# A change to a kernel

A Trainium2 kernel in Tile for eight cores. Each change is traced through the code before it is run; then its result is given, and at the end why.

## The inputs

From the reference program:

~~~python
kernel_name = 'mk_adj_ffn_d1_adj_r2_f22177'
~~~

The reference program's inputs, by name, type and shape, before any split over the cores:

~~~text
x: bfloat16 [2048, 256]
adj: bfloat16 [2048, 2048]
L0_gnn_W_sa: bfloat16 [256, 256]
L0_gnn_a_sa: bfloat16 [1, 512]
L0_gnn_W_gcnb: bfloat16 [256, 256]
L0_gnn_b_gcnb: bfloat16 [256]
L0_gnn_Wa: bfloat16 [1, 512]
L0_gnn_ba: bfloat16 [1]
L0_gnn_Wb: bfloat16 [1, 512]
L0_gnn_bb: bfloat16 [1]
L0_ffn_ln1_g: bfloat16 [256]
L0_ffn_ln1_b: bfloat16 [256]
L0_ffn_ln2_g: bfloat16 [256]
L0_ffn_ln2_b: bfloat16 [256]
L0_ffn_wq: bfloat16 [256, 256]
L0_ffn_bq: bfloat16 [256]
L0_ffn_wk: bfloat16 [256, 256]
L0_ffn_bk: bfloat16 [256]
L0_ffn_wv: bfloat16 [256, 256]
L0_ffn_bv: bfloat16 [256]
L0_ffn_wo: bfloat16 [256, 256]
L0_ffn_bo: bfloat16 [256]
L0_ffn_router_w: bfloat16 [256, 8]
L0_ffn_router_b: bfloat16 [8]
L0_ffn_w1: bfloat16 [8, 256, 1024]
L0_ffn_b1: bfloat16 [8, 1024]
L0_ffn_w2: bfloat16 [8, 1024, 256]
L0_ffn_b2: bfloat16 [8, 256]
~~~

## The kernel

This version passes the check below. Parts that the changes do not touch are left out, as marked.

~~~python
import numpy as np
import concourse.bass as bass
import ml_dtypes
from concourse import mybir
F32 = mybir.dt.float32
F16 = mybir.dt.float16
BF = mybir.dt.bfloat16
U32 = mybir.dt.uint32
ALU = mybir.AluOpType
AF = mybir.ActivationFunctionType
AX = mybir.AxisListType
G8 = [list(range(8))]
EPS = 1e-5
CAP = 410.0
def input_shard_spec():
    s8 = ("core_a", "core_b", "hbm")
    return {"x": (s8, None), "adj": (s8, None)}
def kernel(tc, ins, outs):
    nc = tc.nc
    out = outs[0]
    V, S, T, P, Y = nc.vector, nc.scalar, nc.tensor, nc.gpsimd, nc.sync
    I = {k.replace("L0_gnn_", "").replace("L0_ffn_", ""): v for k, v in ins.items()}
# ... lines 23 to 31 left out
    with tc.sbuf_pool(name="const", bufs=1) as cp, tc.sbuf_pool(name="work", bufs=1) as wp:
        def sb(shape, dt, name, pool=cp):
            return pool.tile(shape, dt, name=name)
        ET = mybir.EngineType
# ... lines 36 to 46 left out
        S.dma_start(out=identb[:], in_=identb_d[:, :])
# ... lines 48 to 50 left out
        S.dma_start(out=asa[:], in_=I["a_sa"].rearrange("o (r d) -> (o r) d", r=2))
# ... lines 52 to 57 left out
        for r, nm in enumerate(["Wa", "Wb"]):
# ... lines 59 to 68 left out
        for r, nm in enumerate(["ln1_g", "ln1_b", "ln2_g", "ln2_b", "bv"]):
            Y.dma_start(out=vecB[r:r + 1, :], in_=row(nm))
        bpr = sb([1, 2, 256], BF, "bpr")
        for m, nm in enumerate(["bq", "bk"]):
            Y.dma_start(out=bpr[:, m, :], in_=row(nm))
        wqkv = sb([128, 3, 2, 256], BF, "wqkv")
        for m, nm in enumerate(["wq", "wk", "wv"]):
            Y.dma_start(out=wqkv[:, m, :, :], in_=I[nm].rearrange("(k p) d -> p k d", p=128))
        wov = sb([128, 2, 256], BF, "wov")
        Y.dma_start(out=wov[:], in_=I["wo"].rearrange("(k p) o -> p k o", p=128))
        boB = sb([128, 256], BF, "boB")
        Y.dma_start(out=boB[:], in_=row("bo").broadcast_to([128, 256]))
        i2 = sb([128, 64], F32, "i2")
        Y.dma_start(out=i2[:], in_=i2_d[:, :])
        nhalf = sb([128, 4], F32, "nhalf")
        P.memset(nhalf[:], -0.5)
        c1 = tc.collective(replica_groups=G8, shared_outs=[sall[:], xnall[:]], sems=3)
        cc = c1.__enter__()
        ones16 = sb([128, 512], F16, "ones16")
        V.memset(ones16[:], 1.0)
        warm = sb([128, 4], F32, "warm")
        S.activation(warm[:], nhalf[:], AF.Exp)
        qk = sb([128, 2, 2048], F16, "qk")
        vaug = sb([128, 16, 64], F16, "vaug")
        def rstd(dst, var, eps, n):
            ve = wp.tile([128, n], F32, name="ve", tag="ve%d" % n, bufs=2)
            V.tensor_scalar(ve[:], var, eps, None, ALU.add)
            P.tensor_tensor(dst, ve[:], nhalf[:, 0:n], ALU.pow)
        def stats1(src, mv, t, name):
            st = wp.tile([128, 6], F32, name=name + "_st", tag="bst", bufs=2)
            V.bn_stats(st[:], src)
            V.bn_aggr(mv[:, t, :], st[:])
        with tc.psum_pool(name="ps1", bufs=1) as pp:
            def warm_pe(n):
                dm = pp.tile([128, 512], F32, name="dm", tag="zp", bufs=1)
                for _ in range(n):
                    T.matmul(dm[:], lhsT=ones16[:, 0:128], rhs=ones16[:], start=True, stop=True)
            warm_pe(7)
            V.memset(vaug[:], 1.0)
            mv0 = sb([128, 2, 2], F32, "mv0")
            for t in range(2):
# ... lines 110 to 112 left out
            wt = pp.tile([128, 2, 256], BF, name="wt", tag="tp", bufs=2)
# ... lines 114 to 116 left out
            WsT = sb([128, 2, 256], BF, "WsT")
            S.copy(WsT[:], wt[:])
            cola = sb([128, 2, 2], F16, "cola")
            tv = pp.tile([128, 2, 2], BF, name="tv", tag="tp", bufs=2)
# ... lines 121 to 123 left out
            vps = pp.tile([128, 2, 2], F32, name="vps", tag="misc", bufs=1)
# ... lines 125 to 128 left out
            for t in range(2):
                V.tensor_scalar(xn[:, t, :], xs[:, t, :], mv0[:, t, 0:1], r0[:, t:t + 1], ALU.subtract, ALU.mult)
            xh = sb([128, 2, 256], F32, "xh")
            v1r = sb([128, 2, 128], F16, "v1r")
            v2c = sb([128, 2, 2], F16, "v2c")
            V.tensor_copy(v2c[:], vps[:])
            for k in range(2):
                V.tensor_copy(v1r[:, k, :], vps[:, k, 0:1].broadcast_to([128, 128]))
            xnT = sb([128, 2, 256], F16, "xnT")
            tp = pp.tile([128, 2, 2, 128], F16, name="tpx", tag="tp", bufs=2)
            for t in range(2):
                for k in range(2):
                    T.transpose(tp[:, k, t, :], xn[:, t, k * 128:(k + 1) * 128], ident16[:])
            S.copy(xnT[:], tp[:].rearrange("p k t i -> p k (t i)"))
            srp = pp.tile([128, 2, 2], F32, name="srp", tag="misc", bufs=1)
            for t in range(2):
                for k in range(2):
                    T.matmul(srp[:, t, :], lhsT=xnT[:, k, t * 128:(t + 1) * 128], rhs=v2c[:, k, :], start=(k == 0), stop=(k == 1))
            slb = pp.tile([128, 256], F32, name="slb", tag="slb", bufs=1)
            for k in range(2):
                T.matmul(slb[:], lhsT=v1r[:, k, :], rhs=xnT[:, k, :], start=(k == 0), stop=(k == 1))
            V.tensor_scalar(sown[:, :, 0], srp[:, :, 1], -1.0, None, ALU.mult)
            S.activation(sown[:, :, 1], sown[:, :, 0], AF.Exp, scale=0.01)
            V.tensor_scalar(xh[:], xs[:], 0.5, None, ALU.add)
            epsl = sb([128, 2], F32, "epsl")
            S.activation(epsl[:], srp[:, :, 0], AF.Exp, scale=0.01)
            if True:
                n0 = cc.remote_dma_broadcast_einops(xnall[:, :, 0, :], xn[:, 0, :], remote_sem=cc.sems[0], repeat="R p f -> S p R f")
                n1 = cc.remote_dma_broadcast_einops(xnall[:, :, 1, :], xn[:, 1, :], remote_sem=cc.sems[1], repeat="R p f -> S p R f")
                n2 = cc.remote_dma_broadcast_einops(sall[:].rearrange("p r a b -> p r (a b)"), sown[:].rearrange("p a b -> p (a b)"), remote_sem=cc.sems[2], repeat="R p f -> S p R f")
                cc.wait_inc(cc.sems[0], n0, acquire=[xnall[:, :, 0, :]])
                cc.wait_inc(cc.sems[1], n1, acquire=[xnall[:, :, 1, :]])
                cc.wait_inc(cc.sems[2], n2, acquire=[sall[:]])
            c1.__exit__(None, None, None)
            P.memset(qk[32:64, :, :], 0.0)
            P.memset(qk[64:128, :, :], 0.0)
            P.memset(qk[32:33, 1, :], 1.0)
            c2 = tc.collective(replica_groups=G8, shared_outs=[qk[0:32, :, :], vaug[:, :, 0:32]], sems=3)
            cc = c2.__enter__()
            adjT = sb([128, 16, 256], BF, "adjT", gp)
            msk = sb([128, 16, 256], BF, "msk", gp)
            for g in range(4):
                tpa = pp.tile([128, 4, 256], BF, name="tpa", tag="tp", bufs=2)
                for jj in range(4):
                    for t in range(2):
                        j = g * 4 + jj
                        T.transpose(tpa[:, jj, t * 128:(t + 1) * 128], adj[:, t, j * 128:(j + 1) * 128], identb[:])
                if g < 3:
                    warm_pe(1)
                (V.tensor_copy if g % 2 else S.copy)(adjT[:, g * 4:(g + 1) * 4, :], tpa[:])
            for g in range(4):
                V.tensor_scalar(msk[:, g * 4:(g + 1) * 4, :], adjT[:, g * 4:(g + 1) * 4, :], 0.0, None, ALU.not_equal)
            colsA = sb([128, 2, 4], F16, "colsA")
            tva = pp.tile([128, 2, 4], BF, name="tva", tag="misc", bufs=1)
# ... lines 183 to 186 left out
            TT = sb([128, 2, 256], F16, "TT")
            tps = pp.tile([128, 2, 256], F32, name="tps", tag="tps", bufs=1)
            for k in range(2):
                for n, j in enumerate(order):
                    T.matmul(tps[:, k, :], lhsT=xnall[:, j // 2, j % 2, k * 128:(k + 1) * 128], rhs=adjT[:, j, :], start=(n == 0), stop=(n == 15))
            eT = sb([128, 16, 256], BF, "eT", gp)
            UT = sb([128, 2, 256], BF, "UT")
            ups = [pp.tile([128, 256], F32, name="ups%d" % k, tag="ups%d" % k, bufs=1) for k in range(2)]
            sme = [pp.tile([128, 4], F32, name="sme%d" % t, tag="tp", bufs=2) for t in range(2)]
            for j in range(16):
                if j % 2 == 0:
                    ea = gp.tile([128, 2, 256], BF, name="ea", tag="ea", bufs=3)
                S.activation(ea[:, j % 2, :], slb[:], AF.Exp, scale=-0.99, bias=sall[:, j // 2, j % 2, 0:1])
                V.tensor_scalar(ea[:, j % 2, :], ea[:, j % 2, :], sall[:, j // 2, j % 2, 1:2], None, ALU.min)
                if j % 2:
                    V.tensor_tensor(eT[:, j - 1:j + 1, :], ea[:], msk[:, j - 1:j + 1, :], ALU.mult)
                    for i in (j - 1, j):
                        for k in range(2):
                            T.matmul(ups[k][:], lhsT=xnall[:, i // 2, i % 2, k * 128:(k + 1) * 128], rhs=eT[:, i, :], start=(i == 0), stop=(i == 15))
                        for t in range(2):
                            T.matmul(sme[t][:, 0:1], lhsT=eT[:, i, t * 128:(t + 1) * 128], rhs=ones16[:, 0:1], start=(i == 0), stop=(i == 15))
                if j == 11:
                    S.copy(TT[:], tps[:])
                if j == 13:
                    sup = pp.tile([128, 2, 2], F32, name="sup", tag="misc", bufs=1)
                    for t in range(2):
                        for k in range(2):
                            T.matmul(sup[:, t, :], lhsT=TT[:, k, t * 128:(t + 1) * 128], rhs=colsA[:, k, 0:4:2], start=(k == 0), stop=False)
                        for k in range(2):
                            T.matmul(sup[:, t, :], lhsT=xnT[:, k, t * 128:(t + 1) * 128], rhs=colsA[:, k, 1:4:2], start=False, stop=(k == 1))
                    gps = pp.tile([128, 2, 256], F32, name="gps", tag="zp", bufs=1)
                    for t in range(2):
                        T.matmul(gps[:, t, :], lhsT=ones16[:, 0:128], rhs=bgz[:], start=True, stop=False)
                        for k in range(2):
                            T.matmul(gps[:, t, :], lhsT=TT[:, k, t * 128:(t + 1) * 128], rhs=W_g[:, k, :], start=False, stop=(k == 1))
                    gate = sb([128, 2, 2], F32, "gate")
                    gl = sb([128, 2, 2], F32, "gl")
                    V.tensor_tensor(gl[:], sup[:], bab[:].rearrange("p (o c) -> p o c", o=1).broadcast_to([128, 2, 2]), ALU.add)
            S.activation(gate[:], gl[:], AF.Tanh, scale=0.5)
            V.tensor_scalar(gate[:], gate[:], 0.5, 0.5, ALU.mult, ALU.add)
            t0 = sb([128, 2, 256], F32, "t0")
            sums = sb([128, 2], F32, "sums")
            x2 = sb([128, 2, 256], F32, "x2")
            mv1 = sb([128, 2, 2], F32, "mv1")
# ... lines 231 to 234 left out
            bvr = sb([128, 2, 128], BF, "bvr")
            S.activation(t0[:, 0, :], gps[:, 0, :], AF.Copy, scale=gate[:, 0, 1:2])
            S.copy(UT[:, 0, :], ups[0][:])
            V.tensor_copy(UT[:, 1, :], ups[1][:])
            xab = pp.tile([128, 2, 256], F32, name="xab", tag="tps", bufs=1)
# ... lines 240 to 244 left out
            tvb = pp.tile([128, 2, 10], BF, name="tvb", tag="tp", bufs=2)
            for k in range(2):
                T.transpose(tvb[:, k, 0:5], vecB[0:5, k * 128:(k + 1) * 128], identb[0:5, 0:5])
            bps = pp.tile([128, 2, 2], F32, name="bps", tag="misc", bufs=1)
            for m in range(2):
                for b in range(2):
                    T.matmul(bps[:, b, m:m + 1], lhsT=bpr[:, m, b:256:2], rhs=ones16[0:1, 0:1], start=True, stop=True)
            for t in range(2):
                V.scalar_tensor_tensor(sums[:, t:t + 1], epsl[:, t:t + 1], 1e-5, sme[t][:, 0:1], ALU.mult, ALU.add)
            V.reciprocal(sums[:], sums[:])
            V.tensor_tensor(gate[:, :, 0], gate[:, :, 0], sums[:], ALU.mult)
            S.activation(t0[:, 1, :], gps[:, 1, :], AF.Copy, scale=gate[:, 1, 1:2])
            t1s, ths = [], []
            for t in range(2):
                t1 = wp.tile([128, 256], F32, name="t1", tag="t1", bufs=2)
                th = wp.tile([128, 256], F32, name="th", tag="th", bufs=2)
# ... lines 261 to 271 left out
            tph = [pp.tile([128, 2, 128], F16, name="tph%d" % k, tag="tp", bufs=2) for k in range(2)]
            for t in range(2):
                V.tensor_scalar(hn[:, t, :], x2[:, t, :], mv1[:, t, 0:1], rr[:, t, 0:1], ALU.subtract, ALU.mult)
                for k in range(2):
                    T.transpose(tph[k][:, t, :], hn[:, t, k * 128:(k + 1) * 128], ident16[:])
            V.tensor_scalar(hT[:, 0, :], tph[0][:].rearrange("p t i -> p (t i)"), cols[:, 0, 0:1], cols[:, 0, 1:2], ALU.mult, ALU.add)
            S.activation(hT[:, 1, :], tph[1][:].rearrange("p t i -> p (t i)"), AF.Identity, scale=cols[:, 1, 0:1], bias=cols[:, 1, 1:2])
            cbB = sb([128, 256], F32, "cbB")
            qkT = sb([128, 2, 2, 256], F16, "qkT")
            vown = sb([128, 2, 256], F16, "vown")
            if True:
                ns = []
                for i, m in enumerate((1, 0)):
                    for b in range(2):
                        qp = pp.tile([128, 256], F32, name="qp", tag=("zp", "tps", "ups0", "ups1")[2 * i + b], bufs=1)
                        for k in range(2):
                            T.matmul(qp[:], lhsT=wqkv[:, m, k, b:256:2], rhs=hT[:, k, :], start=(k == 0), stop=(k == 1))
                        if b:
                            S.activation(qkT[:, b, m, :], qp[:], AF.Identity, bias=bperm[:, b, m:m + 1])
                        else:
                            V.tensor_scalar(qkT[:, b, m, :], qp[:], bperm[:, b, m:m + 1], None, ALU.add)
                    ns.append(cc.remote_dma_broadcast_einops(qk[0:32, m, :].rearrange("p (r t) -> p r t", r=8), qkT[:, :, m, :], remote_sem=cc.sems[i], rearrange="R (S a) b t -> S (a b) R t"))
                for t in range(2):
                    vp = pp.tile([128, 256], F32, name="vp", tag=("slb", "misc")[t], bufs=1)
                    for k in range(2):
                        T.matmul(vp[:], lhsT=hT[:, k, t * 128:(t + 1) * 128], rhs=wqkv[:, 2, k, :], start=(k == 0), stop=(k == 1))
                    (V.tensor_copy if t else S.copy)(vown[:, t, :], vp[:])
                ns.append(cc.remote_dma_broadcast_einops(vaug[:, :, 0:32].rearrange("p (r t) d -> p r t d", r=8), vown[:], remote_sem=cc.sems[2], rearrange="R p t (S d) -> S p R t d"))
                cc.wait_inc(cc.sems[0], ns[0], acquire=[qk[0:32, 1, :]])
                cc.wait_inc(cc.sems[1], ns[1], acquire=[qk[0:32, 0, :]])
                cc.wait_inc(cc.sems[2], ns[2], acquire=[vaug[:, :, 0:32]])
            c2.__exit__(None, None, None)
            ctxn = sb([128, 16, 32], F16, "ctxn")
            ctxall = sb([128, 2, 8, 32], F16, "ctxall")
            c3 = tc.collective(replica_groups=G8, shared_outs=[ctxall[:]], sems=1)
            cc = c3.__enter__()
            for k in range(2):
                S.activation(bvr[:, k, :], cols[:, k, 4:5].broadcast_to([128, 128]), AF.Copy)
            cbp = pp.tile([128, 256], F32, name="cbp", tag="tp", bufs=2)
            for k in range(2):
                T.matmul(cbp[:], lhsT=bvr[:, k, :], rhs=wov[:, k, :], start=(k == 0), stop=(k == 1))
            rstd(rr[:, :, 1], mv1[:, :, 1], EPS, 2)
            V.tensor_tensor(cbB[:], cbp[:], boB[:], ALU.add)
            for t in range(2):
                V.tensor_scalar(y[:, t, :], x2[:, t, :], mv1[:, t, 0:1], rr[:, t, 1:2], ALU.subtract, ALU.mult)
            warm_pe(4)
        gpc.__exit__(None, None, None)
        wtc = tc.sbuf_pool(name="wts", bufs=1)
        wt_p = wtc.__enter__()
        gate_t = sb([1, 8], F16, "gate_t")
        Y.dma_start(out=gate_t[:], in_=vaug[0:1, 15, 0:8])
        rw = sb([128, 2, 8], BF, "rw")
        Y.dma_start(out=rw[:], in_=I["router_w"].rearrange("(k p) e -> p k e", p=128))
        rbB = sb([128, 8], BF, "rbB")
        Y.dma_start(out=rbB[:], in_=row("router_b").broadcast_to([128, 8]))
        tri16 = sb([128, 128], F16, "tri16")
        Y.dma_start(out=tri16[:], in_=tri_d[:, :])
        pid = nc.sync.partition_id()
        ltm = sb([8, 128], F16, "ltm")
        Y.dma_start(out=ltm[:], in_=lt_d[bass.ds(pid, 1), :, :].rearrange("o r p -> (o r) p"))
        b1r = sb([64, 128], BF, "b1r")
        Y.dma_start(out=b1r[:], in_=I["b1"].rearrange("e (b f) -> (e b) f", f=128))
# ... lines 334 to 340 left out
        iota8 = sb([128, 8], F32, "iota8")
        P.iota(iota8[:], [[1, 8]], base=0, channel_multiplier=0, allow_small_or_imprecise_dtypes=True)
        iota18 = sb([128, 8], F32, "iota18")
        P.iota(iota18[:], [[1, 8]], base=1, channel_multiplier=0, allow_small_or_imprecise_dtypes=True)
        iota3 = sb([128, 3, 8], F32, "iota3")
        P.iota(iota3[:], [[1, 3], [0, 8]], base=0, channel_multiplier=0, allow_small_or_imprecise_dtypes=True)
        lims = sb([128, 8, 3], F32, "lims")
        P.iota(lims[:], [[0, 8], [64, 3]], base=64, channel_multiplier=0, allow_small_or_imprecise_dtypes=True)
        iotac = sb([128, 6], F32, "iotac")
        P.iota(iotac[:], [[128, 6]], base=0, channel_multiplier=1, allow_small_or_imprecise_dtypes=True)
        iotas = sb([128, 704], F16, "iotas")
        P.iota(iotas[:], [[1, 704]], base=0, channel_multiplier=0, allow_small_or_imprecise_dtypes=True)
        ysb = sb([128, 6, 256], BF, "ysb")
        apc = tc.sbuf_pool(name="att", bufs=1)
        ap = apc.__enter__()
        SC = 1.0 / float(np.sqrt(32.0))
        with tc.psum_pool(name="ps3", bufs=1) as pp:
            units = [(qc, kt) for qc in range(4) for kt in range(16)]
            groups = [units[0:1]] + [units[i:i + 3] for i in range(1, 64, 3)]
            ctxp = {}
            rcall = sb([128, 16, 1], F32, "rcall")
            cm = sb([128, 80], F16, "cm")
            V.memset(cm[:], 0.0)
            def sample(qc):
                smp = pp.tile([128, 4, 128], F32, name="smp", tag="ctx1", bufs=1)
                for q in range(4):
                    for hf in range(2):
                        a = qc * 512 + q * 128 + hf * 64
                        T.matmul(smp[hf * 64:hf * 64 + 64, q, :], lhsT=qk[:, 0, a:a + 64], rhs=qk[:, 1, 0:2048:16], start=True, stop=True)
                V.tensor_reduce(cm[:, 32 + qc * 4:36 + qc * 4], smp[:], AX.X, ALU.max, negate=True)
            def shift(qc):
                crow = pp.tile([128, 512], F32, name="crow", tag="ctx1", bufs=1)
                for q in range(4):
                    T.matmul(crow[0:64, q * 128:(q + 1) * 128], lhsT=cm[:, qc * 4 + q:qc * 4 + q + 64], rhs=ident16[:], start=True, stop=True)
                (V.tensor_copy if qc else S.copy)(qk[32:33, 0, qc * 512:(qc + 1) * 512], crow[32:33, :])
            def pv(grp, pt):
                for u, (qc, kt) in enumerate(grp):
                    if kt == 0:
                        ctxp[qc] = pp.tile([128, 512], F32, name="ctxp", tag="ctx%d" % (qc % 2), bufs=1)
                    hf = (kt % 2) * 64
                    T.matmul(ctxp[qc][hf:hf + 64, :], lhsT=vaug[:, kt, :], rhs=pt[:, u, :], start=(kt < 2), stop=(kt > 13))
                    if kt == 15:
                        cs = ap.tile([128, 512], F32, name="cs", tag="cs", bufs=2)
                        if qc < 3:
                            V.tensor_copy(cs[:], ctxp[qc][:])
                        else:
                            S.copy(cs[:], ctxp[qc][:])
                        late.append(finish(qc, cs))
            def finish(qc, cs):
                tq = pp.tile([128, 4, 64], F32, name="tq", tag="ctx%d" % (qc % 2), bufs=1)
                for q in range(4):
                    for hf in range(2):
                        a = q * 128 + hf * 64
                        T.matmul(tq[hf * 64:hf * 64 + 64, q, :], lhsT=cs[:, a:a + 64], rhs=i2[:], start=True, stop=True)
                    if qc < 3 and q < 3:
                        yield
                rc = rcall[:, qc * 4:qc * 4 + 4, :]
                V.reciprocal(rc, tq[:, :, 32:33])
                V.tensor_tensor(ctxn[:, qc * 4:qc * 4 + 4, :], tq[:, :, 0:32], rc.broadcast_to([128, 4, 32]), ALU.mult)
            late = []
            sample(0)
            shift(0)
            todo = {1: lambda: sample(1), 2: lambda: shift(1), 3: lambda: sample(2), 4: lambda: shift(2), 5: lambda: sample(3), 6: lambda: shift(3), 10: lambda: V.tensor_tensor(y[:], y[:], cbB[:].rearrange("p (o d) -> p o d", o=1).broadcast_to([128, 2, 256]), ALU.add)}
            def attend(todo):
                pend = []
                for gi, grp in enumerate(groups):
                    n = len(grp)
                    sp = pp.tile([128, 3, 512], F32, name="sp", tag="sp", bufs=2)
                    for u, (qc, kt) in enumerate(grp):
                        for hf in range(2):
                            T.matmul(sp[hf * 64:(hf + 1) * 64, u, :], lhsT=qk[:, 1, kt * 128 + hf * 64:kt * 128 + hf * 64 + 64], rhs=qk[:, 0, qc * 512:(qc + 1) * 512], start=True, stop=True)
                    pt = ap.tile([128, 3, 512], BF, name="pt", tag="pt", bufs=5)
                    S.activation(pt[:, 0:n, :], sp[:, 0:n, :], AF.Exp, scale=SC)
                    pend.append((grp, pt))
                    if len(pend) > 2:
                        pv(*pend.pop(0))
                    if late and next(late[0], 1):
                        late.pop(0)
                    if gi in todo:
                        todo[gi]()
                while pend:
                    pv(*pend.pop(0))
                while late:
                    for _ in late.pop(0):
                        pass
            attend(todo)
            okm = sb([128, 16], F16, "okm")
            bad = sb([1, 1], mybir.dt.int32, "bad")
            V.tensor_scalar(okm[:], rcall[:].rearrange("p a o -> p (a o)"), 1e-30, None, ALU.is_gt)
            fl = pp.tile([1, 16], F32, name="fl", tag="ctx1", bufs=1)
            T.matmul(fl[:], lhsT=ones16[:, 0:1], rhs=okm[:], start=True, stop=True)
            V.tensor_reduce(bad[:], fl[:], AX.X, ALU.min)
            _, (unsafe,) = nc.values_load_multi_w_load_instructions(bad[0:1, 0:1], engines=[ET.PE, ET.Activation, ET.DVE, ET.Pool, ET.SP], min_val=0, max_val=128)
            with tc.If(unsafe < 128, preferred_fallthrough_block=False):
                with tc.For_i(0, 4) as ci:
                    qs = ap.tile([128, 512], F16, name="qs", tag="qs", bufs=1)
                    V.tensor_copy(qs[:], qk[:, 0, bass.ds(ci * 512, 512)])
                    mx = ap.tile([128, 4, 2], F32, name="mx", tag="mx", bufs=1)
                    for q in range(4):
                        for hf in range(2):
                            sm = pp.tile([128, 3, 512], F32, name="sm", tag="sp", bufs=2)
                            for u in range(2):
                                T.matmul(sm[:, u, :], lhsT=qs[0:32, q * 128:(q + 1) * 128], rhs=qk[0:32, 1, hf * 1024 + u * 512:hf * 1024 + u * 512 + 512], start=True, stop=True)
                            V.tensor_reduce(mx[:, q, hf:hf + 1], sm[:, 0:2, :].rearrange("p a b -> p (a b)"), AX.X, ALU.max)
                    V.tensor_reduce(cm[:, 32:36], mx[:], AX.X, ALU.max, negate=True)
                    crow = pp.tile([128, 512], F32, name="crow2", tag="ctx1", bufs=1)
                    for q in range(4):
                        T.matmul(crow[0:64, q * 128:(q + 1) * 128], lhsT=cm[:, q:q + 64], rhs=ident16[:], start=True, stop=True)
                    V.tensor_copy(qs[32:33, :], crow[32:33, :])
                    cx = pp.tile([64, 512], F32, name="cx", tag="ctx0", bufs=1)
                    for g in range(8):
                        sp = pp.tile([128, 3, 512], F32, name="sp2", tag="sp", bufs=2)
                        for u in range(2):
                            kt = 2 * g + u
                            T.matmul(sp[:, u, :], lhsT=qk[:, 1, kt * 128:kt * 128 + 128], rhs=qs[:], start=True, stop=True)
                        pt = ap.tile([128, 3, 512], BF, name="pt2", tag="pt", bufs=5)
                        S.activation(pt[:, 0:2, :], sp[:, 0:2, :], AF.Exp, scale=SC)
                        for u in range(2):
                            kt = 2 * g + u
                            T.matmul(cx[:], lhsT=vaug[:, kt, :], rhs=pt[:, u, :], start=(kt == 0), stop=(kt == 15))
                    cs = ap.tile([64, 512], F32, name="cs2", tag="cs2", bufs=1)
                    V.tensor_copy(cs[:], cx[:])
                    tq = pp.tile([128, 4, 64], F32, name="tq2", tag="ctx1", bufs=1)
                    for q in range(4):
                        T.matmul(tq[:, q, :], lhsT=cs[:, q * 128:(q + 1) * 128], rhs=i2[0:64, :], start=True, stop=True)
                    rc2 = ap.tile([128, 4, 1], F32, name="rc2", tag="rc2", bufs=1)
                    V.reciprocal(rc2[:], tq[:, :, 32:33])
                    V.tensor_tensor(ctxn[:, bass.ds(ci * 4, 4), :], tq[:, :, 0:32], rc2[:].broadcast_to([128, 4, 32]), ALU.mult)
        if True:
            n = cc.remote_dma_broadcast_einops(ctxall[:], ctxn[:], remote_sem=cc.sems[0], rearrange="R p (S t) d -> S p t R d")
            cc.wait_inc(cc.sems[0], n, acquire=[ctxall[:]])
        c3.__exit__(None, None, None)
        apc.__exit__(None, None, None)
        z = sb([128, 2, 256], F32, "z")
        base = sb([128, 2, 256], F32, "base")
# ... lines 476 to 485 left out
        NW = 11
        NS = NW * 64
        with tc.psum_pool(name="ps4", bufs=1) as pp:
            c4 = tc.collective(replica_groups=G8, shared_outs=[cntall[:]], sems=1)
            cc = c4.__enter__()
            b1p = pp.tile([128, 64], BF, name="b1p", tag="hp", bufs=2)
# ... lines 492 to 494 left out
            for t in range(2):
                ctp = pp.tile([128, 2, 128], F16, name="ctp", tag="small", bufs=2)
                for k in range(2):
                    T.transpose(ctp[:, k, :], ctxall[:, t, k * 4:(k + 1) * 4, :].rearrange("p r d -> p (r d)"), ident16[:])
                (S.copy if t else V.tensor_copy)(ctT[:, :, t * 128:(t + 1) * 128], ctp[:])
            S.activation(warm[:], nhalf[:], AF.Gelu)
            for t in range(2):
                op = pp.tile([128, 256], F32, name="op", tag="acc%d" % t, bufs=1)
                for k in range(2):
                    T.matmul(op[:], lhsT=ctT[:, k, t * 128:(t + 1) * 128], rhs=wov[:, k, :], start=(k == 0), stop=(k == 1))
                V.tensor_tensor(z[:, t, :], op[:], y[:, t, :], ALU.add)
                stats1(z[:, t, :], mv2, t, "ln2")
                rstd(r2[:, t:t + 1], mv2[:, t, 1:2], EPS, 1)
            for t in range(2):
                V.tensor_scalar(zn[:, t, :], z[:, t, :], mv2[:, t, 0:1], r2[:, t:t + 1], ALU.subtract, ALU.mult)
            tpz = [pp.tile([128, 2, 128], F16, name="tpz%d" % k, tag="small", bufs=2) for k in range(2)]
            for t in range(2):
                for k in range(2):
                    T.transpose(tpz[k][:, t, :], zn[:, t, k * 128:(k + 1) * 128], ident16[:])
            flat = lambda a: a.rearrange("p t i -> p (t i)")
            V.tensor_scalar(h2T[:, 0, :], flat(tpz[0][:]), cols[:, 0, 2:3], cols[:, 0, 3:4], ALU.mult, ALU.add)
            S.activation(h2T[:, 1, :], flat(tpz[1][:]), AF.Identity, scale=cols[:, 1, 2:3], bias=cols[:, 1, 3:4])
            lgp = pp.tile([128, 2, 8], F32, name="lgp", tag="small", bufs=2)
            mask = sb([128, 2, 8], F16, "mask")
# ... lines 519 to 522 left out
            m1 = sb([128, 2, 8], F32, "m1")
            bc = lambda a, n=2: a.rearrange("p (o e) -> p o e", o=1).broadcast_to([128, n, 8])
            for t in range(2):
                for k in range(2):
                    T.matmul(lgp[:, t, :], lhsT=h2T[:, k, t * 128:(t + 1) * 128], rhs=rw[:, k, :], start=(k == 0), stop=(k == 1))
            V.tensor_tensor(lg[:], lgp[:], bc(rbB[:]), ALU.add)
            for t in range(2):
                V.max(m8[:, t, :], lg[:, t, :])
            for t in range(2):
                V.max_index(i8[:, t, :], m8[:, t, :], lg[:, t, :])
            V.tensor_copy(i8f[:], i8[:, :, 0:2])
            V.tensor_tensor(m1[:], bc(iota8[:]), i8f[:, :, 0:1].broadcast_to([128, 2, 8]), ALU.is_equal)
            V.tensor_tensor(m8[:], bc(iota8[:]), i8f[:, :, 1:2].broadcast_to([128, 2, 8]), ALU.is_equal)
            V.tensor_tensor(mask[:], m1[:], m8[:], ALU.add)
            cnt = pp.tile([128, 8], F32, name="cnt", tag="small", bufs=2)
            for t in range(2):
                T.matmul(cnt[:], lhsT=ones16[:, 0:128], rhs=mask[:, t, :], start=(t == 0), stop=(t == 1))
            V.tensor_copy(cnts[:], cnt[:])
            n = cc.remote_dma_broadcast_einops(cntall[:], cnts[0:1, :], remote_sem=cc.sems[0], repeat="R p e -> S (R p) e")
            cc.wait_inc(cc.sems[0], n, acquire=[cntall[:]])
            c4.__exit__(None, None, None)
            c5 = tc.collective(replica_groups=G8, shared_outs=[finall[:]], sems=2)
            cc = c5.__enter__()
            def ranks(nm, m, before=None):
                rk = pp.tile([128, 2, 8], F32, name=nm, tag="small", bufs=2)
                last = before is None
                for t in range(2):
                    if t:
                        T.matmul(rk[:, 1, :], lhsT=ones16[:, 0:128], rhs=m[:, 0, :], start=True, stop=False)
                    T.matmul(rk[:, t, :], lhsT=tri16[:], rhs=m[:, t, :], start=(t == 0), stop=last)
                    if not last:
                        T.matmul(rk[:, t, :], lhsT=before[:], rhs=cntall[:], start=False, stop=True)
                return rk
# ... lines 556 to 559 left out
            dm = pp.tile([128, 512], F32, name="dm2", tag="yp", bufs=2)
# ... lines 561 to 570 left out
            num = pp.tile([128, 8], F32, name="num", tag="small", bufs=2)
# ... lines 572 to 588 left out
            sel = sb([128, 2, 2], F32, "sel")
            V.tensor_reduce(sel[:], pr[:], AX.X, ALU.add)
            slot = sb([128, 2], F32, "slot")
# ... lines 592 to 611 left out
            def compact(c0, c1):
                for k in range(2):
                    cps = pp.tile([128, 256], F32, name="cps", tag="yp", bufs=2)
                    for t in range(2):
                        T.matmul(cps[:, 0:c1 - c0], lhsT=zn[:, t, k * 128:(k + 1) * 128], rhs=perm[:, t, c0:c1], start=(t == 0), stop=(t == 1))
                    if k:
                        S.activation(h2c[:, k, c0:c1], cps[:, 0:c1 - c0], AF.Identity, scale=cols[:, k, 2:3], bias=cols[:, k, 3:4])
                    else:
                        V.tensor_scalar(h2c[:, k, c0:c1], cps[:, 0:c1 - c0], cols[:, k, 2:3], cols[:, k, 3:4], ALU.mult, ALU.add)
# ... lines 621 to 628 left out
            def hwin(w):
                w1w = w1[:, w, :, :] if w < 8 else wd1[:, w - 8, :, :]
                b1w = b1c[:, w, :] if w < 8 else bd1[:, w - 8, :]
                hp = pp.tile([128, 8, 64], F32, name="hp", tag="hp", bufs=2)
                for fb in range(8):
                    for k in range(2):
                        T.matmul(hp[:, fb, :], lhsT=w1w[:, k, fb * 128:(fb + 1) * 128], rhs=h2c[:, k, w * 64:(w + 1) * 64], start=(k == 0), stop=(k == 1))
                hs = wp.tile([128, 8, 64], F16, name="hs", tag="hs", bufs=3)
                V.tensor_tensor(hs[:], hp[:], b1w.rearrange("p (f o) -> p f o", o=1).broadcast_to([128, 8, 64]), ALU.add)
                gt = wp.tile([128, 8, 64], F16, name="gt", tag="gt", bufs=4)
                S.activation(gt[:], hs[:], AF.Gelu)
                gts[w] = gt
            def ywin(i):
                ws = [w for w in (2 * i, 2 * i + 1) if w < NW]
                yp = pp.tile([128, 256], F32, name="yp", tag="yp", bufs=2)
                for fb in range(8):
                    for w in ws:
                        hf = (w % 2) * 64
                        w2w = w2[:, w, fb, :] if w < 8 else wd2[:, w - 8, fb, :]
                        T.matmul(yp[hf:hf + 64, :], lhsT=gts[w][:, fb, :], rhs=w2w, start=(fb == 0), stop=(fb == 7))
                m = 64 * len(ws)
                S.copy(ysb[0:m, i, :], yp[0:m, :])
            accp = [pp.tile([128, 256], F32, name="accp%d" % t, tag="acc%d" % t, bufs=1) for t in range(2)]
            def unperm(i):
                for t in range(2):
                    T.matmul(accp[t][:], lhsT=permT[:, i, t * 128:(t + 1) * 128], rhs=ysb[:, i, :], start=False, stop=(i == 5))
# ... lines 655 to 661 left out
            rowp = pp.tile([128, 256], F32, name="rowp", tag="small", bufs=2)
# ... lines 663 to 669 left out
            ohp = pp.tile([8, 2, 128], F16, name="ohp", tag="small", bufs=2)
# ... lines 671 to 716 left out
~~~

## The check

Each version is built for the chip and then run in the instruction-level simulator with its race detector on. The run must end, and the outputs must be finite and agree with the reference within bounds. A version can fail by a data race, a semaphore race, a deadlock, NaN or inf, wrong values, a read of memory that it has not written, or a refusal by the build. The simulator fills memory that was never written with NaN and refuses most reads of bytes that still belong to an earlier tile. Tile gives a tile its slot at its first write; tiles of one tag take their slots in the order in which the code first writes them, while other ready work may be reordered; a deadlock over slots is found when the kernel is built.

## Change 1, to the kernel above

~~~diff
--- before.py
+++ after.py
@@ -160,9 +160,9 @@
                 cc.wait_inc(cc.sems[1], n1, acquire=[xnall[:, :, 1, :]])
                 cc.wait_inc(cc.sems[2], n2, acquire=[sall[:]])
             c1.__exit__(None, None, None)
-            P.memset(qk[32:64, :, :], 0.0)
-            P.memset(qk[64:128, :, :], 0.0)
+            P.memset(qk[32:33, 0, :], 0.0)
             P.memset(qk[32:33, 1, :], 1.0)
+            P.memset(qk[96:97, 1, :], 1.0)
             c2 = tc.collective(replica_groups=G8, shared_outs=[qk[0:32, :, :], vaug[:, :, 0:32]], sems=3)
             cc = c2.__enter__()
             adjT = sb([128, 16, 256], BF, "adjT", gp)
@@ -358,83 +358,103 @@
             units = [(qc, kt) for qc in range(4) for kt in range(16)]
             groups = [units[0:1]] + [units[i:i + 3] for i in range(1, 64, 3)]
             ctxp = {}
-            rcall = sb([128, 16, 1], F32, "rcall")
             cm = sb([128, 80], F16, "cm")
             V.memset(cm[:], 0.0)
+            sums = sb([128, 4], F32, "sums")
             def sample(qc):
-                smp = pp.tile([128, 4, 128], F32, name="smp", tag="ctx1", bufs=1)
+                smp = pp.tile([128, 4, 128], F32, name="smp", tag="ctxa", bufs=1)
                 for q in range(4):
                     for hf in range(2):
                         a = qc * 512 + q * 128 + hf * 64
-                        T.matmul(smp[hf * 64:hf * 64 + 64, q, :], lhsT=qk[:, 0, a:a + 64], rhs=qk[:, 1, 0:2048:16], start=True, stop=True)
+                        T.matmul(smp[hf * 64:hf * 64 + 64, q, :], lhsT=qk[0:33, 0, a:a + 64], rhs=qk[0:33, 1, 0:2048:16], start=True, stop=True)
                 V.tensor_reduce(cm[:, 32 + qc * 4:36 + qc * 4], smp[:], AX.X, ALU.max, negate=True)
             def shift(qc):
-                crow = pp.tile([128, 512], F32, name="crow", tag="ctx1", bufs=1)
+                crow = pp.tile([128, 512], F32, name="crow", tag="ctxb", bufs=1)
                 for q in range(4):
                     T.matmul(crow[0:64, q * 128:(q + 1) * 128], lhsT=cm[:, qc * 4 + q:qc * 4 + q + 64], rhs=ident16[:], start=True, stop=True)
-                (V.tensor_copy if qc else S.copy)(qk[32:33, 0, qc * 512:(qc + 1) * 512], crow[32:33, :])
-            def pv(grp, pt):
-                for u, (qc, kt) in enumerate(grp):
-                    if kt == 0:
-                        ctxp[qc] = pp.tile([128, 512], F32, name="ctxp", tag="ctx%d" % (qc % 2), bufs=1)
-                    hf = (kt % 2) * 64
-                    T.matmul(ctxp[qc][hf:hf + 64, :], lhsT=vaug[:, kt, :], rhs=pt[:, u, :], start=(kt < 2), stop=(kt > 13))
-                    if kt == 15:
-                        cs = ap.tile([128, 512], F32, name="cs", tag="cs", bufs=2)
-                        if qc < 3:
-                            V.tensor_copy(cs[:], ctxp[qc][:])
-                        else:
-                            S.copy(cs[:], ctxp[qc][:])
-                        late.append(finish(qc, cs))
-            def finish(qc, cs):
-                tq = pp.tile([128, 4, 64], F32, name="tq", tag="ctx%d" % (qc % 2), bufs=1)
+                c0, c1 = qc * 512, qc * 512 + 512
+                (V.tensor_copy if qc else S.copy)(qk[32:33, 0, c0:c1], crow[32:33, :])
+                if qc:
+                    V.tensor_copy(qk[64:97, 0, c0:c1], qk[0:33, 0, c0:c1])
+            def score(sp, u, qc, kt):
+                p = 64 * (kt % 2) if qc else 0
+                for hf in range(2):
+                    k0 = kt * 128 + hf * 64
+                    T.matmul(sp[hf * 64:(hf + 1) * 64, u, :], lhsT=qk[p:p + 33, 1, k0:k0 + 64], rhs=qk[p:p + 33, 0, qc * 512:(qc + 1) * 512], start=True, stop=True)
+            cur = {}
+            def pv(pt, u, qc, kt):
+                if kt == 0:
+                    for h, nm in enumerate(("ctxa", "ctxb")):
+                        cur[h] = pp.tile([128, 512], F32, name=nm, tag=nm, bufs=1)
+                o = (kt % 2) * 64
+                for h in range(2):
+                    T.matmul(cur[h][o:o + 64, :], lhsT=vaug[h * 64:h * 64 + 64, kt, :], rhs=pt[h * 64:h * 64 + 64, u, :], start=(kt < 2), stop=(kt > 13))
+            def merge(qc):
+                cs = ap.tile([128, 512], F32, name="cs", tag="cs", bufs=2)
+                V.scalar_tensor_tensor(cs[:], cur[0][:], 1.0, cur[1][:], ALU.mult, ALU.add, accum_out=sums[:, qc:qc + 1])
+                cur[2] = cs
+            def flip(qc):
+                cs = cur[2]
+                tq = pp.tile([128, 4, 64], F32, name="tq", tag="ctxa", bufs=1)
                 for q in range(4):
                     for hf in range(2):
                         a = q * 128 + hf * 64
                         T.matmul(tq[hf * 64:hf * 64 + 64, q, :], lhsT=cs[:, a:a + 64], rhs=i2[:], start=True, stop=True)
-                    if qc < 3 and q < 3:
-                        yield
-                rc = rcall[:, qc * 4:qc * 4 + 4, :]
-                V.reciprocal(rc, tq[:, :, 32:33])
-                V.tensor_tensor(ctxn[:, qc * 4:qc * 4 + 4, :], tq[:, :, 0:32], rc.broadcast_to([128, 4, 32]), ALU.mult)
-            late = []
+                rc = ap.tile([128, 4, 1], F32, name="rc", tag="rc", bufs=2)
+                V.reciprocal(rc[:], tq[:, :, 32:33])
+                V.tensor_tensor(ctxn[:, qc * 4:qc * 4 + 4, :], tq[:, :, 0:32], rc[:].broadcast_to([128, 4, 32]), ALU.mult)
+            bad = sb([1, 1], mybir.dt.int32, "bad")
+            okm = sb([1, 4], F32, "okm")
+            sel = sb([128, 1], F32, "sel")
+            V.memset(sel[:], 0.0)
+            V.memset(sel[32:33, :], 1.0)
+            V.memset(sel[96:97, :], 1.0)
+            def judge():
+                fl = pp.tile([1, 4], F32, name="fl", tag="ctxb", bufs=1)
+                T.matmul(fl[:], lhsT=sel[:], rhs=sums[:], start=True, stop=True)
+                V.tensor_scalar(okm[:], fl[:], 1e30, 0.0, ALU.is_lt, ALU.add, accum_out=bad[:, 0:1])
+            work = []
+            for c in range(1, 4):
+                work += [(c - 1, 350, lambda c=c: sample(c)), (c, 300, lambda c=c: shift(c))]
             sample(0)
             shift(0)
-            todo = {1: lambda: sample(1), 2: lambda: shift(1), 3: lambda: sample(2), 4: lambda: shift(2), 5: lambda: sample(3), 6: lambda: shift(3), 10: lambda: V.tensor_tensor(y[:], y[:], cbB[:].rearrange("p (o d) -> p o d", o=1).broadcast_to([128, 2, 256]), ALU.add)}
-            def attend(todo):
-                pend = []
-                for gi, grp in enumerate(groups):
-                    n = len(grp)
-                    sp = pp.tile([128, 3, 512], F32, name="sp", tag="sp", bufs=2)
-                    for u, (qc, kt) in enumerate(grp):
-                        for hf in range(2):
-                            T.matmul(sp[hf * 64:(hf + 1) * 64, u, :], lhsT=qk[:, 1, kt * 128 + hf * 64:kt * 128 + hf * 64 + 64], rhs=qk[:, 0, qc * 512:(qc + 1) * 512], start=True, stop=True)
-                    pt = ap.tile([128, 3, 512], BF, name="pt", tag="pt", bufs=5)
-                    S.activation(pt[:, 0:n, :], sp[:, 0:n, :], AF.Exp, scale=SC)
-                    pend.append((grp, pt))
-                    if len(pend) > 2:
-                        pv(*pend.pop(0))
-                    if late and next(late[0], 1):
-                        late.pop(0)
-                    if gi in todo:
-                        todo[gi]()
-                while pend:
-                    pv(*pend.pop(0))
-                while late:
-                    for _ in late.pop(0):
-                        pass
-            attend(todo)
-            okm = sb([128, 16], F16, "okm")
-            bad = sb([1, 1], mybir.dt.int32, "bad")
-            V.tensor_scalar(okm[:], rcall[:].rearrange("p a o -> p (a o)"), 1e-30, None, ALU.is_gt)
-            fl = pp.tile([1, 16], F32, name="fl", tag="ctx1", bufs=1)
-            T.matmul(fl[:], lhsT=ones16[:, 0:1], rhs=okm[:], start=True, stop=True)
-            V.tensor_reduce(bad[:], fl[:], AX.X, ALU.min)
-            _, (unsafe,) = nc.values_load_multi_w_load_instructions(bad[0:1, 0:1], engines=[ET.PE, ET.Activation, ET.DVE, ET.Pool, ET.SP], min_val=0, max_val=128)
-            with tc.If(unsafe < 128, preferred_fallthrough_block=False):
+            V.tensor_copy(qk[64:96, 1, :], qk[0:32, 1, :])
+            last = 0
+            slot = 0
+            for gi, grp in enumerate(groups):
+                n = len(grp)
+                sp = pp.tile([128, 3, 512], F32, name="sp", tag="sp", bufs=2)
+                for u, (qc, kt) in enumerate(grp):
+                    score(sp, u, qc, kt)
+                pt = ap.tile([128, 3, 512], BF, name="pt", tag="pt", bufs=6)
+                S.activation(pt[:, 0:n, :], sp[:, 0:n, :], AF.Exp, scale=SC)
+                for u, (qc, kt) in enumerate(grp):
+                    work.append((gi + 2, 110, lambda pt=pt, u=u, qc=qc, kt=kt: pv(pt, u, qc, kt)))
+                    if kt == 15:
+                        if qc < 3:
+                            work.append((gi + 2, 0, lambda qc=qc: merge(qc)))
+                            work.append(("+", 500, lambda qc=qc: flip(qc)))
+                            work.append(("+", 0, lambda: None))
+                        else:
+                            work += [(99, 0, lambda: merge(3)), (99, 0, judge), (99, 0, lambda: flip(3))]
+                if gi == 8:
+                    V.tensor_tensor(y[:], y[:], cbB[:].rearrange("p (o d) -> p o d", o=1).broadcast_to([128, 2, 256]), ALU.add)
+                room = 420 * n - sum(110 if qc else 216 for qc, kt in grp)
+                while work and room > 0:
+                    at, cost, act = work[0]
+                    if (last + 1 if at == "+" else at) > gi:
+                        break
+                    work.pop(0)
+                    act()
+                    last = gi
+                    room -= cost
+            for at, cost, act in work:
+                act()
+            _, (unsafe,) = nc.values_load_multi_w_load_instructions(bad[0:1, 0:1], engines=[ET.PE, ET.Activation, ET.DVE, ET.Pool, ET.SP], min_val=0, max_val=4)
+            with tc.If(unsafe < 4, preferred_fallthrough_block=False):
                 with tc.For_i(0, 4) as ci:
                     qs = ap.tile([128, 512], F16, name="qs", tag="qs", bufs=1)
-                    V.tensor_copy(qs[:], qk[:, 0, bass.ds(ci * 512, 512)])
+                    V.tensor_copy(qs[0:33, :], qk[0:33, 0, bass.ds(ci * 512, 512)])
                     mx = ap.tile([128, 4, 2], F32, name="mx", tag="mx", bufs=1)
                     for q in range(4):
                         for hf in range(2):
@@ -443,24 +463,24 @@
                                 T.matmul(sm[:, u, :], lhsT=qs[0:32, q * 128:(q + 1) * 128], rhs=qk[0:32, 1, hf * 1024 + u * 512:hf * 1024 + u * 512 + 512], start=True, stop=True)
                             V.tensor_reduce(mx[:, q, hf:hf + 1], sm[:, 0:2, :].rearrange("p a b -> p (a b)"), AX.X, ALU.max)
                     V.tensor_reduce(cm[:, 32:36], mx[:], AX.X, ALU.max, negate=True)
-                    crow = pp.tile([128, 512], F32, name="crow2", tag="ctx1", bufs=1)
+                    crow = pp.tile([128, 512], F32, name="crow2", tag="ctxa", bufs=1)
                     for q in range(4):
                         T.matmul(crow[0:64, q * 128:(q + 1) * 128], lhsT=cm[:, q:q + 64], rhs=ident16[:], start=True, stop=True)
                     V.tensor_copy(qs[32:33, :], crow[32:33, :])
-                    cx = pp.tile([64, 512], F32, name="cx", tag="ctx0", bufs=1)
+                    cx = pp.tile([64, 512], F32, name="cx", tag="ctxb", bufs=1)
                     for g in range(8):
                         sp = pp.tile([128, 3, 512], F32, name="sp2", tag="sp", bufs=2)
                         for u in range(2):
                             kt = 2 * g + u
-                            T.matmul(sp[:, u, :], lhsT=qk[:, 1, kt * 128:kt * 128 + 128], rhs=qs[:], start=True, stop=True)
-                        pt = ap.tile([128, 3, 512], BF, name="pt2", tag="pt", bufs=5)
+                            T.matmul(sp[:, u, :], lhsT=qk[0:33, 1, kt * 128:kt * 128 + 128], rhs=qs[0:33, :], start=True, stop=True)
+                        pt = ap.tile([128, 3, 512], BF, name="pt2", tag="pt", bufs=6)
                         S.activation(pt[:, 0:2, :], sp[:, 0:2, :], AF.Exp, scale=SC)
                         for u in range(2):
                             kt = 2 * g + u
                             T.matmul(cx[:], lhsT=vaug[:, kt, :], rhs=pt[:, u, :], start=(kt == 0), stop=(kt == 15))
                     cs = ap.tile([64, 512], F32, name="cs2", tag="cs2", bufs=1)
                     V.tensor_copy(cs[:], cx[:])
-                    tq = pp.tile([128, 4, 64], F32, name="tq2", tag="ctx1", bufs=1)
+                    tq = pp.tile([128, 4, 64], F32, name="tq2", tag="ctxa", bufs=1)
                     for q in range(4):
                         T.matmul(tq[:, q, :], lhsT=cs[:, q * 128:(q + 1) * 128], rhs=i2[0:64, :], start=True, stop=True)
                     rc2 = ap.tile([128, 4, 1], F32, name="rc2", tag="rc2", bufs=1)
~~~

### Trace

1. The hunks in order.
 - Prologue: two large `P.memset` calls on `qk[32:64]` and `qk[64:128]` are replaced. Row 32 of plane 0 is now set to 0, and row 96 of plane 1 is set to 1.
 - `rcall` goes. A new `sums` [128,4] F32 comes from `cp`, a name already used by an earlier [128,2] tile.
 - `sample` and `shift` use tags `ctxa` and `ctxb` and 33-row operands. `shift` copies rows 0:33 to rows 64:97.
 - `score` picks row base 0 or 64.
 - `pv` splits the contraction into two halves, into two banks.
 - `merge` adds the two banks with `accum_out`; `flip` replaces `finish`.
 - `judge` writes `bad` (int32) through `accum_out`, using `sel` and `okm`.
 - A `work` list replaces `todo`, `late` and `pend`. `pt` has 6 slots and the threshold becomes 4.
 - The fallback branch uses 33-row operands and the new tags.

2. Does any read reach a `qk` byte that is no longer initialised? Rows 33 to 63 and 97 to 127 are now never written. The readers are `qk[0:33, ...]`, `qk[p:p+33, ...]` with p equal to 0 or 64, and `qs[0:33, :]`.
 - Plane 1, rows 64:96 come from `V.tensor_copy(qk[64:96, 1, :], qk[0:32, 1, :])`, and row 96 from the memset.
 - Plane 0, rows 64:97 come from the copy in `shift` for qc 1 to 3. At qc=0, `p = 64 * (kt % 2) if qc else 0` gives p=0, so the uncopied columns 0:512 are not read there.
 - `sample` reads row 32 of plane 0 as 0 before `shift` writes it.
 Every printed read is covered.

3. Are the copies in `shift` issued before the scores that need them?
 - gi=0: room is 420-216=204. `sample(1)` costs 350 and room falls to -146.
 - gi=1: room is 1260-648=612. `shift(1)` and `sample(2)` run, leaving -38.
 - gi=2: `shift(2)` and `sample(3)` run.
 - gi=3: `shift(3)` runs, leaving 312, then the `pv` calls for units 0, 1 and 2 run.
 Units 16 to 18 form group 6, so qc=1 is first scored at gi=6. All shifts precede it in the code, and Tile tracks those dependencies.

4. Does the budget starve `pt` or swap slot order?
 - gi=4: units 3 to 6 run; gi=5: units 7 to 9.
 - gi=7: units 13 to 15 run, then `merge(0)`. `flip(0)` is marked "+", so it needs gi=8.
 - gi=9: the empty item passes, then units 16 to 21 run.
 - The middle boundary is unit 31, first in group 11: its `pv` and `merge(1)` run at gi=13, `flip(1)` at 14, and units 32 and 33 at 15. Group 11's `pt` is thus finished before group 17 needs the sixth slot back.
 - The last chunk has `merge(3)`, `judge` and `flip(3)` at 99, run by the closing loop.
 For `ctxa` the order is sample, `cur[0]`, `tq`, `cur[0]`, and so on. For `ctxb` it is crow, `cur[1]`, and finally `fl`. Each tenant's readers come earlier in the list than the next tenant's first write, so no slot cycle appears.

5. Can two row tiles collide in one bank? For even and odd kt, `score` uses row bases 0 and 64. Within a group each unit has its own `sp[:, u, :]`, 512 fp32, one bank. The next use of that slot follows the activation. In `pv`, half h of the rows writes only `cur[h]`, so the two row tiles have two banks. The Trainium skill (PSUM page) warns that different row tiles must not share a bank concurrently; this separation meets that. `start=(kt < 2)` opens the accumulation once for partitions 0:64 and once for 64:128, different quadrants, so neither clear touches the other. PSUM holds 2*3+1+1=8 banks.

6. Are the operands of `merge` legal? The line is `V.scalar_tensor_tensor(cs[:], cur[0][:], 1.0, cur[1][:], ALU.mult, ALU.add, accum_out=sums[:, qc:qc + 1])`. Both `cur[0]` and `cur[1]` are made by `pp.tile`, and `pp` is a PSUM pool. The Trainium skill (PSUM page) states that a VectorE instruction takes at most one tensor input from PSUM, and that with two the second reads as zeros without an error. Neither input is a pointer scalar, so no exemption applies. The passing code's corresponding calls have one PSUM tensor each: `epsl` with `sme[t]`, or `op` with `y`. Either a build-time rule rejects this, or on the chip the halves `vaug[64:128]` vanish from numerator and denominator. The result would then be a finite attention over half the keys.

7. Is `judge` legal? `fl` is an F32 matmul result of `sel` (ones on rows 32 and 96) and `sums`; the four columns are the denominators summed over each chunk. Overflow gives inf or NaN, the comparison fails, and the count falls below 4. The logic is sound. The output, though, is `accum_out=bad[:, 0:1]` with `bad` declared `mybir.dt.int32`. The skill (page on DVE scalar operands and state) states that the instruction reading the accumulator fails a type check at compile time on int32 tensors. The replaced code wrote `bad` as the ordinary output of `V.tensor_reduce`, not through an accumulator. This is a second refusal, independent of step 6.

8. Do the reused names clash? The earlier `sums` is last read by the `gate` multiply, before this phase, so even a shared slot is free. `sel` is rebound later, after `judge` has read it. The Python integer `slot` is unused before `slot` becomes a tile. `c0, c1` in `shift` are local, so the collective's `c1` is untouched. These close.

9. Does the fallback still fit? `crow2` and `tq2` take `ctxa` in turn, and `cx` takes `ctxb`. `qs[0:33]` is fully written before `rhs=qs[0:33, :]`. `unsafe` is bounded at 4 and compared with 4. No fault here.

10. Slots, reads and bank ordering all close. The two faults left are both operand rules on VectorE, met on every schedule while the kernel is being built: two PSUM tensor inputs in `merge`, and an int32 accumulator output in `judge`. `merge` is built first. If the builder accepts both, the zero-read of the second PSUM input would give wrong values. The forecast is a refusal by the build, with some doubt over which of the two checks the builder itself makes.

Verdict before the run: the build refuses it (chance of passing: 27 in 100).

### Result

The version was refused by the build.

~~~text
AssertionError: scalar_tensor_tensor: in0 and in1 cannot both be in PSUM; an instruction reads at most one non-scalar input from PSUM (copy one to SBUF first)
~~~

## Trying a fix

Step 6 of the trace found it: in `merge`, `in0` is `cur[0][:]` and `in1` is `cur[1][:]`, both from the PSUM pool `pp`. One must reach SBUF first. `cs` can hold it without a new tile. Step 7's int32 `accum_out=bad[:, 0:1]` is mended too, through F32.

~~~diff
--- before.py
+++ after.py
@@ -392,5 +392,6 @@
             def merge(qc):
                 cs = ap.tile([128, 512], F32, name="cs", tag="cs", bufs=2)
-                V.scalar_tensor_tensor(cs[:], cur[0][:], 1.0, cur[1][:], ALU.mult, ALU.add, accum_out=sums[:, qc:qc + 1])
+                V.tensor_copy(cs[:], cur[0][:])
+                V.scalar_tensor_tensor(cs[:], cs[:], 1.0, cur[1][:], ALU.mult, ALU.add, accum_out=sums[:, qc:qc + 1])
                 cur[2] = cs
             def flip(qc):
@@ -406,4 +407,5 @@
             bad = sb([1, 1], mybir.dt.int32, "bad")
             okm = sb([1, 4], F32, "okm")
+            nok = sb([1, 1], F32, "nok")
             sel = sb([128, 1], F32, "sel")
             V.memset(sel[:], 0.0)
@@ -413,5 +415,6 @@
                 fl = pp.tile([1, 4], F32, name="fl", tag="ctxb", bufs=1)
                 T.matmul(fl[:], lhsT=sel[:], rhs=sums[:], start=True, stop=True)
-                V.tensor_scalar(okm[:], fl[:], 1e30, 0.0, ALU.is_lt, ALU.add, accum_out=bad[:, 0:1])
+                V.tensor_scalar(okm[:], fl[:], 1e30, 0.0, ALU.is_lt, ALU.add, accum_out=nok[:])
+                V.tensor_copy(bad[:], nok[:])
             work = []
             for c in range(1, 4):
~~~

The sum now reads `cs` from SBUF and only `cur[1]` from PSUM; overwriting `cs` element by element in place is safe. The accumulator lands in F32, and the copy turns a whole count of at most 4 into int32. Space grows by the one-element `nok` only. What remains is a fault hidden behind the refusal, such as the SBUF total with six `pt` slots, the reused names, or the 33-row operands; the slot order holds on recount. Chance of passing: 77 in 100.

The patched version passed the check.

The run confirms that `merge` builds and gives right values with one PSUM input; nothing was run on a chip. The patch removes the fault itself: one input of the sum is now in SBUF. The try's words on step 7's int32 output, "is mended too", treat a second fault as known. The message names only `scalar_tensor_tensor`.

## Why change 1 failed

The rule that decides the case is a limit on VectorE operands: an instruction takes at most one tensor input from PSUM, and the constant 1.0 in `merge` does not count. The Trainium skill (PSUM) gives it, and the builder enforces it. Before the change each chunk accumulated in one PSUM tile, `ctxp[qc]`, and one plain copy moved it to `cs`, so no second PSUM input was ever needed.

On a chip. The build refuses this version, so no program exists and nothing reaches a chip.

The trace in hindsight. Step 6 decided it, tracing both inputs to the PSUM pool and quoting the limit, though it left open whether the builder enforces it; the result settles that. Step 7 rests on the skill page's type check for int32, but its "This is a second refusal, independent of step 6" is firmer than the runs allow: the message stops at `merge`, and the patched version replaced both lines together. Step 10 counts that second fault in "The two faults left are both operand rules on VectorE"; only the one in `merge` is confirmed. The recounted numbers in steps 3 to 5 agree with the code: room 204 and 612, gi=7 for `merge(0)`, group 11 for unit 31, and 8 banks.

To carry over. When a change splits an accumulation over two PSUM tiles and adds them in one VectorE instruction, trace each non-scalar input to its pool: at most one may be in PSUM, so the other must be in SBUF when the instruction reads it.
